# A change to a kernel

A Trainium2 kernel in raw Bass. Each change is traced through the code before it is run; then its result is given, and at the end why.

## The inputs

From the reference program:

~~~python
kernel_name = 'mk_seq_preln_d4_jaxref_r8_3e2077'
~~~

The reference program's inputs, by name, type and shape:

~~~text
L0_attn_x: float32 [16, 256, 128]
L0_attn_WQ: float32 [128, 128]
L0_attn_WK: float32 [128, 128]
L0_attn_WV: float32 [128, 128]
L0_attn_WO: float32 [128, 128]
L0_ffn_Wr: float32 [128, 8]
L0_ffn_br: float32 [8]
L0_ffn_W1: float32 [8, 128, 512]
L0_ffn_b1: float32 [8, 512]
L0_ffn_W2: float32 [8, 512, 128]
L0_ffn_b2: float32 [8, 128]
L1_attn_Wq: float32 [128, 128]
L1_attn_Wk: float32 [128, 128]
L1_attn_Wv: float32 [128, 128]
L1_attn_Wo: float32 [128, 128]
L1_ffn_g1: float32 [128]
L1_ffn_g2: float32 [128]
L1_ffn_Wq: float32 [128, 128]
L1_ffn_Wkc: float32 [32, 128]
L1_ffn_Wvc: float32 [32, 128]
L1_ffn_Wo: float32 [128, 128]
L1_ffn_Wr: float32 [8, 128]
L1_ffn_expert_bias: float32 [8]
L1_ffn_sW1: float32 [128, 128]
L1_ffn_sW2: float32 [128, 128]
L1_ffn_sW3: float32 [128, 128]
L1_ffn_eW1: float32 [8, 128, 128]
L1_ffn_eW2: float32 [8, 128, 128]
L1_ffn_eW3: float32 [8, 128, 128]
L2_attn_wqkv: float32 [128, 384]
L2_attn_wo: float32 [128, 128]
L2_ffn_n1_w: float32 [128]
L2_ffn_qkv_w: float32 [384, 128]
L2_ffn_o_w: float32 [128, 128]
L2_ffn_n2_w: float32 [128]
L2_ffn_gate_w: float32 [8, 128]
L2_ffn_up_w: float32 [512, 128]
L2_ffn_down_w: float32 [128, 512]
L3_attn_w_qkv: float32 [384, 128]
L3_attn_b_qkv: float32 [384]
L3_attn_w_out: float32 [128, 128]
L3_attn_b_out: float32 [128]
L3_ffn_qweights: int32 [6, 128, 128]
L3_ffn_scales: float32 [6, 128, 8]
L3_ffn_biases: float32 [6, 128]
L3_ffn_lora_a: float32 [6, 32, 128]
L3_ffn_lora_b: float32 [6, 128, 32]
L3_ffn_ln_gamma: float32 [3, 128]
L3_ffn_ln_beta: float32 [3, 128]
~~~

## The kernel

This version passes the check below. Parts that the changes do not touch are left out, as marked.

~~~python
from contextlib import ExitStack
import numpy as np
import concourse.bass as bass
from concourse import mybir
ALU = mybir.AluOpType
ACT = mybir.ActivationFunctionType
F32 = mybir.dt.float32
F32R = mybir.dt.float32r
BF16 = mybir.dt.bfloat16
U32 = mybir.dt.uint32
I32 = mybir.dt.int32
AX = mybir.AxisListType
P = 128
BATCH, SEQ = 16, 256
PAIR = 2
TOK = PAIR * SEQ
TILES = TOK // P
PASSES = BATCH // PAIR
HEADS, HD = 16, 8
GROUPS, QUAD = 4, 32
HPG = HEADS // GROUPS
V1 = HD + 1
V2 = 2 * V1
EXPERTS = 8
# ... lines 25 to 27 left out
MQH, MQD = 4, 32
MV1 = MQD + 1
BANKS = 4
# ... lines 31 to 38 left out
STAGES = {
# ... lines 40 to 53 left out
    "causal2": [("g", 1)] + HEADED,
    "mlp": [("g", 1), ("router", EXPERTS), ("up", FF0), ("down", FF0)],
    "arccos": [("q", P), ("k", P), ("v", P), ("o", P), ("bq", 1), ("bk", 1), ("bv", P), ("bo", 1)],
# ... lines 57 to 62 stand in the diff
        first, names = at, {}
        for name, width in parts:
            names[name] = (at, width)
# ... lines 66 to 68 left out
class Turn:
    def __init__(self, register, shift):
        self.register, self.shift = register, shift
    def count(self, per_pass, more):
        fixed = self.shift * per_pass + more
        return fixed if self.register is None else self.register * per_pass + fixed
class Signal:
    def __init__(self, sem, counts, ahead=0):
        self.sem, self.base, self.total, self.ahead = sem, {}, 0, ahead
        for stage in sorted(counts, key=ORDER.index):
            self.base[stage] = self.total
            self.total += counts[stage]
    def at(self, turn, stage, n=1):
        return turn.count(self.total, self.ahead + self.base[stage] + n)
    def before(self, turn):
        return turn.count(self.total, self.ahead)
ORDER = ["load", "causal0", "moe0", "causal1", "mqa", "moe1", "linear", "causal2", "mlp",
         "arccos", "qlora", "block0_in", "block0", "block1_in", "block1", "block2_in", "block2"]
CAUSAL = ("causal0", "causal1", "causal2")
# ... lines 88 to 106 stand in the diff
RESID = ["load", "causal0", "moe0", "causal1", "mqa", "moe1", "linear", "causal2", "mlp", "arccos",
         "block0_in", "block0", "block1_in", "block1", "block2_in", "block2"]
MROUNDS = PAIR * 3
MSETS = MROUNDS * 2
ESETS = PAIR * HPG
TRIOS = (3, 3, 2)
CSETS = GROUPS * len(TRIOS)
HEADW = SEQ + P
QSETS = PAIR * 2
UNITS = PAIR * 2
# ... lines 117 to 146 stand in the diff
    for half in halves:
        for _ in half:
            pass
# ... lines 150 to 183 stand in the diff
        self.wbc = self.qk
        self.v18 = sb("v18", [P, TILES, HEADS, V2])
        self.v9 = self.v18[:, :, :, 0:V1]
        if self.front:
            self.rden = sb("rden", [P, PAIR, 2 * MQH])
# ... lines 189 to 206 stand in the diff
        self.part_hi = scratch[:, 6 * TOK:7 * TOK]
        self.parts = {s: [parts[:, j * TOK:(j + 1) * TOK] for j in range(HPG)] for s in HEADED_STAGES}
        self.parts["arccos"] = [] if self.front else [self.y[:], self.z[:], self.sq[:], self.cen[:]]
# ... lines 210 to 216 left out
        self.gate = scratch[:, 5 * TOK:7 * TOK].rearrange("p (s t) -> p s t", s=2)
        self.lg, self.pr, self.t8, self.wtok = (sb(n, [P, TILES, EXPERTS]) for n in ("lg", "pr", "t8", "wtok"))
# ... lines 219 to 225 stand in the diff
        self.resid = signal("resid", {r: 1 for r in RESID}, ahead=1)
        self.norm_mean = signal("norm_mean", {n: 1 for n in centred})
# ... lines 228 to 238 left out
        self.q_ready = signal("q_ready", {s: 2 for s in HEADED_STAGES + ("arccos",)} | {"mqa": 1})
        self.k_ready = signal("k_ready", {s: 2 for s in HEADED_STAGES + ("arccos",)} | {"mqa": 1})
        self.v_ready = signal("v_ready", {s: 1 for s in ATTENTION})
        self.max_ps = signal("max_ps", {s: MSETS for s in CAUSAL} | {"mqa": 2 * TILES})
        self.max_done = signal("max_done", {s: MSETS for s in CAUSAL} | {"mqa": 2 * TILES})
        self.max_pair = signal("max_pair", {s: 1 for s in CAUSAL + ("mqa",)})
        self.negm_high = signal("negm_high", {s: 1 for s in CAUSAL + ("mqa",)})
        self.negm_ps = signal("negm_ps", {s: 1 for s in CAUSAL + ("mqa",)})
        self.negm_ready = signal("negm_ready", {s: 1 for s in CAUSAL + ("mqa",)})
        self.score_ps = signal("score_ps", {s: CSETS for s in CAUSAL} | {"linear": 2 * ESETS, "mqa": QSETS, "arccos": 2 * UNITS})
# ... lines 249 to 295 left out
        return self.z if stage in ("mqa", "causal2") else self.x
def build(nc, x_dram, w_dram, qw_dram, out_dram):
    cols, width = columns()
    with ExitStack() as ctx:
        def sb(name, shape, dt=F32):
            return ctx.enter_context(nc.sbuf_tensor(name, shape, dt))
        def sem(name):
# ... lines 303 to 336 stand in the diff
            src, _, centred, _, _, gain = NORMS[n]
            yield
            if centred:
                yield
                pe.wait_ge(*source(h, turn, n))
                nc.tensor.matmul(h.ps[:, centre_bank(n), :], C("centre"), h.buf[src][:], start=True, stop=True)\
                    .then_inc(h.norm_mean.sem, 1)
# ... lines 344 to 350 stand in the diff
            src, _, centred, eps, _, _ = NORMS[n]
            yield
# ... lines 353 to 356 left out
            else:
                yield
                act.wait_ge(*source(h, turn, n))
                nc.scalar.activation(h.sq[:], h.buf[src][:], ACT.Square).then_inc(h.norm_sq.sem, 1)
# ... lines 361 to 364 left out
            if n in TWICE:
                nc.scalar.activation(h.cen[:], h.ps[:, 1, :], ACT.Ln, scale=RMS_SCALE, bias=C("eps56")).then_inc(h.norm_ln.sem, 1)
                nc.scalar.activation(h.sq[:], h.ps[:, 1, :], ACT.Ln, bias=C(eps)).then_inc(h.norm_ln.sem, 1)
# ... lines 368 to 370 left out
            else:
                nc.scalar.activation(h.sq[:], h.ps[:, 1, :], ACT.Ln, bias=C(eps)).then_inc(h.norm_ln.sem, 1)
# ... lines 373 to 375 left out
        def norm_dve(dve, h, turn, n):
            src, dst, centred, _, _, gain = NORMS[n]
            yield
# ... lines 379 to 389 stand in the diff
                centred_x = h.ps[:, centre_bank(n), :]
                nc.vector.scalar_tensor_tensor(out=h.buf[dst][:], in0=centred_x, scalar=W(gain, "g"), in1=h.cen[:],
# ... lines 392 to 395 left out
            elif centred:
                nc.vector.tensor_tensor(h.buf[dst][:], h.ps[:, centre_bank(n), :], h.sq[:], ALU.mult).then_inc(h.norm_out.sem, 1)
# ... lines 398 to 403 stand in the diff
            for t in range(TILES):
                last = nc.tensor.matmul(h.ps[:, bank, t * n:(t + 1) * n], h.xn[:, t * P:(t + 1) * P], w,
                                        start=True, stop=True)
# ... lines 407 to 413 stand in the diff
                    pe.wait_ge(h.norm_out.sem, h.norm_out.at(turn, s, 2))
                last = nc.tensor.matmul(h.ps[:, g, :], W(s, "q")[:, g * P:(g + 1) * P], h.xn[:], start=True, stop=True)
# ... lines 416 to 428 left out
        def high_act(act, ps, high, sign, done):
            nc.scalar.activation(high.bitcast(F32R), ps, ACT.Copy, scale=C(sign)).then_inc(done.sem, 1)
# ... lines 431 to 433 left out
        def headed_project_act(act, h, turn, s):
            for i, (ps_sig, sign, high) in enumerate(((h.q_ps, "q_sign", h.q_high), (h.k_ps, "k_sign", h.k_high))):
                yield
                for c in range(2):
                    two = slice(2 * c, 2 * c + 2)
                    yield
                    act.wait_ge(ps_sig.sem, ps_sig.at(turn, s, c + 1))
                    if s == "linear":
                        nc.scalar.activation(h.rect[:, two, :], h.ps[:, two, :], ACT.Relu).then_inc(h.rect_ready.sem, 1)
# ... lines 443 to 450 left out
            nc.scalar.activation(h.v18[:].rearrange("p t h (c d) -> p (t h) c d", c=2)[:, :, :, 0:HD],
                                 values.unsqueeze(2).broadcast_to([P, TILES * HEADS, 2, HD]), ACT.Copy).then_inc(h.v_ready.sem, 1)
# ... lines 453 to 458 left out
        def split_queries_dve(dve, h, turn, s, src):
            for c in range(2):
                two = slice(2 * c, 2 * c + 2)
# ... lines 462 to 464 left out
        def split_keys_dve(dve, h, turn, s, src):
            for c in range(2):
                two = slice(2 * c, 2 * c + 2)
# ... lines 468 to 470 left out
        def mset(m):
            b, part, js = m // 6, m // 2 % 3, slice(2 * (m % 2), 2 * (m % 2) + 2)
# ... lines 473 to 507 left out
        def max_dve(dve, h, turn, s):
            for m in range(MSETS):
                yield
                b, qt, keys, g0, ng, js = mset(m)
                yield
                dve.wait_ge(h.max_ps.sem, h.max_ps.at(turn, s, m + 1))
                into = max_columns(h, slice(2 * b + qt, 2 * b + qt + 1), 0)[:, 0, js, g0:g0 + ng]
                nc.vector.tensor_reduce(into, h.ps[:, js, :].rearrange("p j (g k) -> p j g k", k=keys),
                                        AX.X, ALU.max, negate=True).then_inc(h.max_done.sem, 1)
            yield from max_end_dve(dve, h, turn, s, MSETS)
# ... lines 518 to 526 left out
        def trio(e):
            g, i = e // len(TRIOS), e % len(TRIOS)
            first = sum(TRIOS[:i])
# ... lines 530 to 606 left out
        def linear_pv_pe(pe, h, turn, s, e):
# ... lines 608 to 616 left out
            for g in range(GROUPS):
                hd = HPG * g + j
                out = h.ps[rows(g, V2), 3, b * SEQ:(b + 1) * SEQ]
                first, second = h.v18[:, 2 * b, hd, :], h.v18[:, 2 * b + 1, hd, :]
# ... lines 621 to 676 left out
        def heads_out_pe(pe, h, turn, s):
            yield
            pe.wait_ge(h.part_ready.sem, h.part_ready.at(turn, s, UNITS if s == "arccos" else HPG))
            for bank, pick, done in ((1, "den", h.den_ps), (0, "dense", h.yT_ps)):
                for j in range(HPG):
                    if s == "arccos":
                        part, chosen = h.parts[s][j], C(pick)[:, j * P:(j + 1) * P]
                    else:
                        part, chosen = h.split_parts[:, j * TOK:(j + 1) * TOK], picks[pick][:, j * P:(j + 1) * P]
                    last = nc.tensor.matmul(h.ps[:, bank, :], chosen, part, start=(j == 0), stop=(j == HPG - 1))
                last.then_inc(done.sem, 1)
            yield
            pe.wait_ge(h.yT_ready.sem, h.yT_ready.at(turn, s))
            nc.tensor.matmul(h.ps[:, 1, :], W(s, "o"), h.xn[:], start=True, stop=True).then_inc(h.o_ps.sem, 1)
        def heads_out_act(act, h, turn, s):
# ... lines 692 to 696 left out
            if s == "linear":
                nc.scalar.activation(recip, h.ps[:, 1, :], ACT.Ln, bias=C("lin_eps")).then_inc(h.den_ln.sem, 1)
# ... lines 699 to 703 left out
        def heads_out_dve(dve, h, turn, s):
# ... lines 705 to 707 left out
            nc.vector.tensor_tensor(h.xn[:], h.ps[:, 0, :], h.recip[s], ALU.mult).then_inc(h.yT_ready.sem, 1)
            yield from residual_dve(dve, h, turn, s)
        def residual_dve(dve, h, turn, s):
# ... lines 711 to 713 left out
            if s == "arccos":
                nc.vector.scalar_tensor_tensor(out=r[:], in0=h.ps[:, 1, :], scalar=W(s, "bo"), in1=r[:],
                                               op0=ALU.add, op1=ALU.add).then_inc(h.resid.sem, 1)
            else:
                nc.vector.tensor_tensor(r[:], r[:], h.ps[:, 1, :], ALU.add).then_inc(h.resid.sem, 1)
# ... lines 719 to 761 left out
        def mqa_out_pe(pe, h, turn, s):
# ... lines 763 to 769 left out
            nc.tensor.matmul(h.ps[:, 1, :], W(s, "o"), h.xn[:], start=True, stop=True).then_inc(h.o_ps.sem, 1)
        def mqa_out_act(act, h, turn, s):
            yield
            act.wait_ge(h.yT_ps.sem, h.yT_ps.at(turn, s))
# ... lines 774 to 780 stand in the diff
            values_pe(h, 2, W(s, "v"), MQD)
            for m in range(TILES):
# ... lines 783 to 857 left out
        def mqa_dve(dve, h, turn, s):
# ... lines 859 to 871 left out
                yield
                yield from mqa_norm_dve(dve, h, turn, s, b)
# ... lines 874 to 880 stand in the diff
            values_pe(h, 2, W(s, "v"), P)
            yield
            for i, (bank, square) in enumerate(((3, h.sq), (0, h.cen))):
                yield
                pe.wait_ge(h.arc_sq.sem, h.arc_sq.at(turn, s, i + 1))
                nc.tensor.matmul(h.ps[:, bank, :], C("blk8"), square[:], start=True, stop=True).then_inc(h.arc_norm_ps.sem, 1)
# ... lines 887 to 938 left out
        def arccos_act(act, h, turn, s):
# ... lines 940 to 956 left out
            for i, (sign, high) in enumerate((("q_sign", h.q_high), ("k_sign", h.k_high))):
                yield
                for c in range(2):
                    two = slice(2 * c, 2 * c + 2)
# ... lines 961 to 965 left out
            for u in range(UNITS):
                cosines = h.cosines[:, u % 2, :]
# ... lines 968 to 980 left out
        def arccos_sums_dve(dve, h, turn, s, u):
            yield
            dve.wait_ge(h.arc_pass.sem, h.arc_pass.at(turn, s, ARC_STEPS * (u + 1)))
            for kt in range(2):
                nc.vector.tensor_reduce(
                    h.nsum[:, kt, :].rearrange("p (g2 j) -> p j g2", g2=2),
                    h.cosines[:, u % 2, kt * 4 * TOK:(kt + 1) * 4 * TOK].rearrange("p (j g2 q) -> p j g2 q", g2=2, q=SEQ),
                    AX.X, ALU.add).then_inc(h.nsum_step.sem, 1)
# ... lines 989 to 999 left out
        def arccos_dve(dve, h, turn, s):
            yield
            dve.wait_ge(h.v_ps.sem, h.v_ps.at(turn, s))
            nc.vector.tensor_tensor(h.v9[:, :, :, 0:HD].rearrange("p t h d -> p (t h) d"),
                                    h.ps[:, 2, :].rearrange("p (h d) -> p h d", d=HD),
                                    W(s, "bv").unsqueeze(1).broadcast_to([P, TILES, P])
                                    .rearrange("p t (h d) -> p t h d", d=HD), ALU.add).then_inc(h.v_ready.sem, 1)
# ... lines 1007 to 1039 left out
                if 0 < u <= UNITS:
                    yield
            yield from heads_out_dve(dve, h, turn, s)
# ... lines 1043 to 1049 stand in the diff
            last.then_inc(h.logits_ps.sem, 1)
            if s == "moe0":
                yield
# ... lines 1053 to 1075 left out
        def router_act(act, h, turn, s):
# ... lines 1077 to 1091 left out
            else:
                yield
                act.wait_ge(h.wbc_ps.sem, h.wbc_ps.at(turn, s))
                nc.scalar.activation(h.wbc[:, 0:BANKS, :], h.ps[:], ACT.Copy).then_inc(h.wbc_ready.sem, 1)
        def router_dve(dve, h, turn, s):
            n = 0
            def step(ins, then_max=False):
# ... lines 1099 to 1102 left out
                if then_max:
                    dve.sem_inc(wait_carrier)
# ... lines 1105 to 1126 left out
            first, second = t8[:, :, 0:1], t8[:, :, 1:2]
# ... lines 1128 to 1166 left out
        def moe0_pe(pe, h, turn, s):
            yield from router_pe(pe, h, turn, s)
            w1, w2 = W(s, "w1"), W(s, "w2")
            for f in range(FSETS + 1):
# ... lines 1171 to 1181 left out
                if f > 0:
                    e, part = (f - 1) // 2, (f - 1) % 2
# ... lines 1184 to 1204 left out
        def moe0_dve(dve, h, turn, s):
            yield from router_dve(dve, h, turn, s)
            for e in range(EXPERTS):
# ... lines 1208 to 1214 left out
                nc.vector.scalar_tensor_tensor(out=h.tmp, in0=h.ps[:, 2 + e % 2, :], scalar=W(s, "b2")[:, e:e + 1],
                                               in1=h.wbc[:, e, :], op0=ALU.add, op1=ALU.mult).then_inc(h.ffn_taken.sem, 1)
# ... lines 1217 to 1219 left out
                nc.vector.tensor_tensor(h.x[:], h.x[:], h.tmp, ALU.add).then_inc(done.sem, 1)
# ... lines 1221 to 1249 left out
        def moe1_dve(dve, h, turn, s):
            yield from router_dve(dve, h, turn, s)
            for e in range(EXPERTS + 2):
# ... lines 1253 to 1262 left out
                if e > 0:
# ... lines 1264 to 1273 left out
                    yield
                    dve.wait_ge(h.ffn_taken.sem, h.ffn_taken.at(turn, s, f + 1))
# ... lines 1276 to 1283 stand in the diff
                yield
                if f > 0:
# ... lines 1286 to 1308 left out
        def mlp_dve(dve, h, turn, s):
# ... lines 1310 to 1316 left out
            nc.vector.tensor_tensor(h.z[:], h.z[:], h.tmp, ALU.add).then_inc(h.ffn_added.sem, 1)
            yield
            dve.wait_ge(h.ffn_added.sem, h.ffn_added.at(turn, s))
            nc.vector.tensor_tensor(h.x[:], h.x[:], h.z[:], ALU.add).then_inc(h.resid.sem, 1)
        def block_pe(pe, h, turn, s):
            i = int(s[-1])
            yield
            if i == 0:
                yield
                pe.wait_ge(h.norm_out.sem, h.norm_out.at(turn, "qlora"))
            else:
                pe.wait_ge(h.resid.sem, h.resid.at(turn, f"block{i - 1}"))
# ... lines 1329 to 1335 left out
        def block_act(act, h, turn, s):
# ... lines 1337 to 1342 left out
            nc.scalar.activation(h.sq[:], h.xn[:], ACT.Gelu, scale=W("qlora", "gamma")[:, i:i + 1],
                                 bias=W("qlora", "beta")[:, i:i + 1]).then_inc(h.gelu_ready.sem, 1)
        def block_dve(dve, h, turn, s):
# ... lines 1346 to 1349 left out
            nc.vector.tensor_scalar(h.y[:], h.ps[:, 2, :], bias[:, 2 * i:2 * i + 1], None, ALU.add).then_inc(h.resid.sem, 1)
# ... lines 1351 to 1354 left out
            nc.vector.scalar_tensor_tensor(out=out[:], in0=h.ps[:, 3, :], scalar=bias[:, 2 * i + 1:2 * i + 2],
                                           in1=h.z[:], op0=ALU.add, op1=ALU.add).then_inc(done.sem, 1)
            if i == 2:
                yield
                dve.wait_ge(h.lin_sum.sem, h.lin_sum.at(turn, s))
                nc.vector.tensor_tensor(h.z[:], h.x[:], h.y[:], ALU.add).then_inc(h.resid.sem, 1)
# ... lines 1361 to 1364 left out
            in_table[0] = name
        def run(eng, runs, stage_of, before_back=None):
# ... lines 1367 to 1431 stand in the diff
            pe.wait_ge(consts_ready, CONSTS)
            run(pe, PE_RUNS, {"norm": norm_pe, "causal": headed_pe, "linear": headed_pe, "mqa": mqa_pe, "moe0": moe0_pe,
                     "moe1": moe1_pe, "mlp": mlp_pe, "arccos": arccos_pe, "block": block_pe}, lora_pe)
        @block.scalar
        def _(act):
            act.wait_ge(loaded["const"], 16)
            act.wait_ge(consts_ready, CONSTS)
            run(act, ACT_RUNS, {"norm": norm_act, "causal": headed_act, "linear": headed_act, "mqa": mqa_act, "moe0": moe0_act,
# ... lines 1440 to 1446 stand in the diff
            dve.wait_ge(loaded["lora"], 16)
# ... lines 1448 to 1454 stand in the diff
            dve.wait_ge(loaded["const"], 16)
            dve.wait_ge(loaded["masks"], 16)
            nc.vector.tensor_copy(ident_bf[:], C("ident")).then_inc(consts_ready, 1)
            nc.vector.tensor_copy(mask_q[:], W("masks", "mask_q")).then_inc(consts_ready, 1)
            nc.vector.tensor_copy(before_bf[:], W("masks", "before")).then_inc(consts_ready, 1)
            nc.vector.tensor_copy(max_rows[:], C("max_rows")).then_inc(consts_ready, 1)
# ... lines 1461 to 1468 stand in the diff
    p = np.arange(P)
    head, dim = p // HD, p % HD
# ... lines 1471 to 1473 left out
    den = np.zeros((P, HPG, P), np.float32)
    for first in (0, V1):
        den[QUAD * (head // HPG) + first + HD, head % HPG, p] = 1.0
    dense = np.zeros((P, HPG, P), np.float32)
    for first in (0, V1):
# ... lines 1479 to 1487 left out
    return {"ident": np.eye(P, dtype=np.float32), "blk8": (head[:, None] == head[None, :]).astype(np.float32),
# ... lines 1489 to 1494 left out
            "iota": np.tile(np.arange(EXPERTS, dtype=np.float32), (P, 1)), "eps5": col(1e-5), "eps6": col(1e-6), "eps56": col(1e-11),
            "half": col(0.5), "one": col(1.0), "ln1024": col(np.log(1024.0)), "lin_eps": col(LIN_EPS), "den": den.reshape(P, -1), "dense": dense.reshape(P, -1)}
def _quadrants(w, rows_first):
    heads = w.reshape(P, HPG, GROUPS, HD).transpose(0, 2, 1, 3) if rows_first else w.reshape(P, GROUPS, HPG, HD)
    return np.tile(heads[:, :, :, None, :], (1, 1, 1, QUAD // HD, 1)).reshape(P, GROUPS * P)
# ... lines 1500 to 1506 left out
def kernel(**inputs):
# ... lines 1508 to 1516 left out
    both = {n: np.concatenate([a[f"L1_ffn_e{n}"], a[f"L1_ffn_s{n}"][None]], 0) for n in ("W1", "W2", "W3")}
    parts = {
# ... lines 1519 to 1524 left out
        "mqa": {"g": a["L1_ffn_g1"][:, None], "q": a["L1_ffn_Wq"].T, "k": np.tile(a["L1_ffn_Wkc"].T, (1, MQH)),
# ... lines 1526 to 1545 left out
    args.append(nc.dram_tensor("out_dram", (P, BATCH * SEQ), F32, kind="ExternalOutput").ap())
# ... lines 1547 to 1550 left out
~~~

## The check

Each version is built for the chip and then run in the instruction-level simulator with its race detector on. The run must end, and the outputs must be finite and agree with the reference within bounds. A version can fail by a data race, a semaphore race, a deadlock, NaN or inf, wrong values, a read of memory that it has not written, or a refusal by the build. The simulator fills memory that was never written with NaN and refuses most reads of bytes that still belong to an earlier tile.

## Change 1, to the kernel above

~~~diff
--- before.py
+++ after.py
@@ -57,6 +57,8 @@
     "qlora": [("bias", 6), ("gamma", 3), ("beta", 3)],
 }
 ONCE = ("masks", "lora")
+LOADS = {"const": ("const",), "masks": ("masks",), "first": ("causal0",), "moe0": ("moe0",), "front": ("causal1", "mqa", "moe1"),
+         "lora": ("lora",), "back": ("qlora", "linear"), "late": ("causal2", "mlp", "arccos")}
 def columns():
     out, at = {}, 0
     for stage, parts in STAGES.items():
@@ -88,19 +90,19 @@
 HEADED_STAGES = ("causal0", "causal1", "linear", "causal2")
 ATTENTION = HEADED_STAGES + ("mqa", "arccos")
 NORMS = {
-    "causal0": ("x", "xn", True, "eps5", ("resid", "load"), None),
-    "moe0": ("x", "xn", True, "eps5", ("resid", "causal0"), None),
-    "causal1": ("x", "xn", True, "eps5", ("resid", "moe0"), None),
-    "mqa": ("x", "xn", True, "eps5", ("resid", "causal1"), "mqa"),
-    "moe1": ("z", "xn", False, "eps6", ("resid", "mqa"), "moe1"),
-    "linear": ("x", "xn", True, "eps5", ("handed", "moe1"), None),
-    "causal2": ("x", "xn", True, "eps5", ("resid", "linear"), "causal2"),
-    "mlp": ("z", "xn", False, "eps6", ("resid", "causal2"), "mlp"),
-    "arccos": ("x", "xn", True, "eps5", ("resid", "mlp"), None),
-    "qlora": ("x", "z", True, "eps5", ("resid", "arccos"), None),
-    "block0": ("y", "xn", True, "eps5", ("resid", "block0_in"), None),
-    "block1": ("y", "xn", True, "eps5", ("resid", "block1_in"), None),
-    "block2": ("y", "xn", True, "eps5", ("resid", "block2_in"), None),
+    "causal0": ("x", "xn", True, "eps5", "load", None),
+    "moe0": ("x", "xn", True, "eps5", "causal0", None),
+    "causal1": ("x", "xn", True, "eps5", "moe0", None),
+    "mqa": ("x", "xn", True, "eps5", "causal1", "mqa"),
+    "moe1": ("z", "xn", False, "eps6", "mqa", "moe1"),
+    "linear": ("x", "xn", True, "eps5", "load", None),
+    "causal2": ("x", "xn", True, "eps5", "linear", "causal2"),
+    "mlp": ("z", "xn", False, "eps6", "causal2", "mlp"),
+    "arccos": ("x", "xn", True, "eps5", "mlp", None),
+    "qlora": ("x", "z", True, "eps5", "arccos", None),
+    "block0": ("y", "xn", True, "eps5", "block0_in", None),
+    "block1": ("y", "xn", True, "eps5", "block1_in", None),
+    "block2": ("y", "xn", True, "eps5", "block2_in", None),
 }
 TWICE = ("mqa", "causal2")
 RMS_SCALE = 1.0 + 1e-6
@@ -117,30 +119,19 @@
 UHEADS = HEADS // 2
 ARC_STEPS = 6
 FSETS = EXPERTS * 2
-PE_RUNS = (
-    1, 2, 1, 1, 1, 2, 2, 2, 2, 1, 2, 2, 2, 10, 1, 8, 1, 8, 1, 3, 3, 1, 2, 2, 2, 3, 2, 2, 1, 1, 1, 1, 1, 2, 2, 2,
-    1, 1, 1, 1, 1, 1, 1, 1, 1, 1, 1, 2, 2, 2, 1, 3, 2, 1, 2, 2, 1, 2, 1, 2, 1, 2, 1, 2, 2, 2, 1, 2, 1, 2, 2, 2,
-    1, 1, 1, 4, 1, 2, 2, 3, 1, 1, 2, 2, 2, 3, 1, 4, 1, 1, 1, 1, 2, 3, 1, 1, 2, 1, 1, 1, 2, 2, 1, 2, 2, 2, 1, 14,
-    3, 1, 2, 1, 2, 2, 1, 1, 1, 2, 2, 2, 1, 1, 1, 1, 4, 1, 2, 2, 2, 1, 1, 1, 5, 3, 2, 1, 1, 1, 4, 1, 70,
-)
-ACT_RUNS = (
-    1, 3, 2, 3, 3, 5, 3, 4, 2, 1, 1, 22, 2, 3, 2, 1, 2, 2, 14, 2, 2, 2, 2, 2, 1, 2, 2, 5, 2, 5, 2, 2, 3, 5, 2,
-    2, 3, 2, 1, 7, 2, 4, 7, 5, 4, 3, 4, 2, 4, 3, 4, 7, 5, 3, 3, 3, 4, 3, 12, 28, 15, 3, 2, 2, 3, 3, 4, 2, 1, 3,
-    1, 9, 2, 2, 2, 3, 2, 1, 72,
-)
-DVE_RUNS = (
-    1, 1, 1, 2, 2, 3, 3, 2, 3, 1, 4, 4, 2, 3, 2, 4, 4, 1, 4, 1, 4, 3, 4, 3, 2, 12, 2, 18, 2, 2, 2, 4, 4, 2, 3,
-    1, 2, 1, 1, 3, 2, 3, 2, 4, 2, 4, 2, 7, 2, 3, 1, 1, 1, 1, 1, 2, 1, 26, 2, 2, 3, 2, 2, 1, 1, 2, 5, 1, 4, 1, 4,
-    2, 10, 1, 5, 1, 1, 2, 2, 3, 74,
-)
+REGION = 67392
+PE_RUNS = {"fronts": (), "both": (0, 9999), "backs": ()}
+ACT_RUNS = {"fronts": (), "both": (0, 9999), "backs": ()}
+DVE_RUNS = {"fronts": (), "both": (0, 9999), "backs": ()}
 FRONT = [("norm", "causal0"), ("causal", "causal0"), ("norm", "moe0"), ("moe0", "moe0"), ("norm", "causal1"),
          ("causal", "causal1"), ("norm", "mqa"), ("mqa", "mqa"), ("norm", "moe1"), ("moe1", "moe1")]
 BACK = [("norm", "linear"), ("linear", "linear"), ("norm", "causal2"), ("causal", "causal2"),
         ("norm", "mlp"), ("mlp", "mlp"), ("norm", "arccos"), ("arccos", "arccos"), ("norm", "qlora"),
         ("block", "block0"), ("block", "block1"), ("block", "block2")]
 def weave(runs, halves):
-    for half in halves:
-        next(half)
+    if runs:
+        for half in halves:
+            next(half)
     for i, steps in enumerate(runs):
         for _ in range(steps):
             next(halves[i % 2], None)
@@ -150,34 +141,48 @@
 def in_turn(parts, turn, stage_of):
     for kind, name in parts:
         yield from stage_of[kind](turn, name)
+class Region:
+    def __init__(self, nc, ctx, name, size):
+        self.nc, self.ctx, self.name, self.size = nc, ctx, name, size
+        ctx.enter_context(nc.sbuf_tensor(f"{name}_region", [P, size // 4], F32))
+        self.base = nc.sbuf_base - size
+        self.ps = ctx.enter_context(nc.psum_tensor(f"{name}_ps", [P, BANKS, 512], F32))
+        self.sems, self.spent = {}, {}
+    def sem(self, sig):
+        if sig not in self.sems:
+            self.sems[sig] = self.ctx.enter_context(self.nc.semaphore(f"{self.name}_{sig}"))
+        return self.sems[sig]
 class Half:
-    def __init__(self, nc, ctx, name, parts):
-        stages = {n for _, n in parts} | {f"block{i}_in" for i in range(3)} | {"load"}
-        self.front = parts is FRONT
+    def __init__(self, region, name, parts, passes):
+        nc = region.nc
+        stages = {n for _, n in parts} | {"load"}
+        self.front, self.region, self.passes = parts is FRONT, region, passes
         if not self.front:
-            stages -= {"load"}
-        else:
-            stages -= {f"block{i}_in" for i in range(3)}
+            stages |= {f"block{i}_in" for i in range(3)}
         norms = [n for kind, n in parts if kind == "norm"] + [n for kind, n in parts if kind == "block"]
-        def sb(buf, shape, dt=F32):
-            return ctx.enter_context(nc.sbuf_tensor(f"{name}_{buf}", shape, dt))
+        def sb(buf, shape, dt=F32, size=4):
+            out = nc.alloc_sbuf_tensor_at(f"{name}_{buf}", shape, dt, offset=region.base + used[0])
+            used[1] = used[0]
+            used[0] += -(-size * int(np.prod(shape[1:])) // 32) * 32
+            assert used[0] <= region.size
+            return out
         def rounded(buf, shape, first=0):
-            return nc.alloc_sbuf_tensor_at(f"{name}_{buf}", shape, F32R, offset=last_at[0] + 4 * first)
-        def at_last(buf, shape):
-            out = sb(buf, shape)
-            last_at[0] = nc.sbuf_base - 4 * int(np.prod(shape[1:]))
-            return out
-        last_at = [0]
+            return nc.alloc_sbuf_tensor_at(f"{name}_{buf}", shape, F32R, offset=region.base + used[1] + 4 * first)
+        used = [0, 0]
         def signal(sig, counts, ahead=0):
             mine = {s: n for s, n in counts.items() if s in stages}
-            return Signal(ctx.enter_context(nc.semaphore(f"{name}_{sig}")), mine, ahead) if mine else None
-        self.ps = ctx.enter_context(nc.psum_tensor(f"{name}_ps", [P, BANKS, 512], F32))
+            if not mine:
+                return None
+            out = Signal(region.sem(sig), mine, region.spent.get(sig, ahead))
+            region.spent[sig] = out.ahead + passes * out.total
+            return out
+        self.ps = region.ps
         self.x = sb("x", [P, TOK])
         self.z = sb("z", [P, TOK])
         self.xn = sb("xn", [P, TOK])
         self.cen = sb("cen", [P, TOK])
         self.sq = sb("sq", [P, TOK])
-        self.qk = at_last("qk", [P, 2 * GROUPS, TOK])
+        self.qk = sb("qk", [P, 2 * GROUPS, TOK])
         qkr = rounded("qkr", [P, 2 * GROUPS, TOK])
         self.q4, self.k4 = self.qk[:, 0:GROUPS, :], self.qk[:, GROUPS:, :]
         self.q4r, self.k4r = qkr[:, 0:GROUPS, :], qkr[:, GROUPS:, :]
@@ -189,18 +194,17 @@
             self.v33 = sb("v33", [P, TILES, MV1])
             self.xin = sb("xin", [P, TOK])
             scratch = sb("scratch", [P, 7 * TOK])
-            parts = at_last("parts", [P, HPG * TOK])
+            parts = sb("parts", [P, HPG * TOK])
             self.split_parts = rounded("split_parts", [P, HPG * TOK])
             self.negm, self.maxTr = sb("negm", [P, TILES, P]), sb("maxTr", [P, TOK], F32R)
             self.ytok = scratch[:, 6 * TOK:7 * TOK].rearrange("p (t c) -> p t c", t=TILES)
         else:
             self.vs = sb("vs", [P, 2, UHEADS, V1])
             self.nsum = sb("nsum", [P, 2, UHEADS])
-            scratch = at_last("cosines", [P, 2 * 2 * UHEADS * SEQ])
+            scratch = sb("cosines", [P, 2 * 2 * UHEADS * SEQ])
             self.cosines = scratch[:, :].rearrange("p (u c) -> p u c", u=2)
             self.maxTr = rounded("maxTr", [P, TOK], 13 * TOK)
             self.split_parts = rounded("split_parts", [P, HPG * TOK], 8 * TOK)
-            self.scratch = scratch
             parts = scratch[:, 8 * TOK:12 * TOK]
             self.negm = scratch[:, 12 * TOK:13 * TOK].rearrange("p (t c) -> p t c", t=TILES)
             self.y = sb("y", [P, TOK])
@@ -219,7 +223,7 @@
         if self.front:
             self.ixf, self.oh1, self.oh2, self.ohs = (sb(n, [P, TILES, EXPERTS]) for n in ("ixf", "oh1", "oh2", "ohs"))
             self.ix = sb("ix", [P, TILES, EXPERTS], U32)
-            self.ohs_bf = sb("ohs_bf", [P, TILES, EXPERTS], BF16)
+            self.ohs_bf = sb("ohs_bf", [P, TILES, EXPERTS], BF16, 2)
         self.s1, self.s2, self.s3, self.s4 = (sb(n, [P, TILES, 1]) for n in ("s1", "s2", "s3", "s4"))
         self.buf = {"x": self.x, "z": self.z, "xn": self.xn, "y": None if self.front else self.y}
         centred = [n for n in norms if NORMS[n][2]]
@@ -303,34 +307,47 @@
             return ctx.enter_context(nc.semaphore(name))
         skip = cols["const"][0]
         wts = sb("wts", [P, width - skip])
+        wts_base = nc.sbuf_base - 4 * (width - skip)
+        picks = {}
+        for n in ("den", "dense"):
+            first = cols["const"][2][n][0] - skip
+            picks[n] = nc.alloc_sbuf_tensor_at(f"picks_{n}", [P, HPG * P], F32R, offset=wts_base + 4 * first)
         weff = sb("weff", [P, 6 * P])
+        weff_int = nc.alloc_sbuf_tensor_at("weff_int", [P, 6 * P], I32, offset=nc.sbuf_base - 4 * 6 * P)
         ident_bf, mask_q, before_bf, ones_bf = (
             sb(n, [P, P], BF16) for n in ("ident_bf", "mask_q", "before_bf", "ones_bf"))
-        zero_bf = sb("zero_bf", [P, 1], BF16)
+        zero_bf, spare = sb("zero_bf", [P, 1], BF16), sb("spare", [P, 1])
         max_rows = sb("max_rows", [P, GROUPS], F32R)
-        picks = {n: sb(f"picks_{n}", [P, HPG * P], F32R) for n in ("den", "dense")}
-        front, back = Half(nc, ctx, "front", FRONT), Half(nc, ctx, "back", BACK)
-        once = back.scratch[:, 0:skip]
-        qint = back.scratch[:, skip:skip + 6 * P].bitcast(I32)
+        handed = [sb(f"handed{i}", [P, TOK]) for i in range(2)]
+        one, two = Region(nc, ctx, "one", REGION), Region(nc, ctx, "two", REGION)
+        one_front, two_front = Half(one, "front", FRONT, PASSES - 1), Half(two, "front2", FRONT, 1)
+        two_back, one_back = Half(two, "back", BACK, PASSES - 1), Half(one, "back2", BACK, 1)
+        def once_at(s):
+            first = cols["arccos" if s == "masks" else "causal2"][0] - skip
+            return wts[:, first:first + cols[s][1] - cols[s][0]]
         def W(stage, name):
             at, n = cols[stage][2][name]
-            return once[:, at:at + n] if stage in ONCE else wts[:, at - skip:at - skip + n]
+            if stage in ONCE:
+                return once_at(stage)[:, at - cols[stage][0]:at - cols[stage][0] + n]
+            return wts[:, at - skip:at - skip + n]
         def C(name):
             return W("const", name)
-        loaded = {s: sem(f"loaded_{s}") for s in STAGES}
+        loaded = {g: sem(f"loaded_{g}") for g in LOADS}
+        group = {s: g for g, stages in LOADS.items() for s in stages}
         qint_loaded = sem("qint_loaded")
         consts_ready = sem("consts_ready")
         wait_carrier = sem("wait_carrier")
         dequant_step = sem("dequant_step")
         lora_ps = sem("lora_ps")
         weff_ready = sem("weff_ready")
-        xin_loaded = sem("xin_loaded")
+        xin_loaded = {one_front: sem("xin_loaded"), two_front: sem("xin2_loaded")}
+        moved = sem("moved")
         out_stored = sem("out_stored")
+        def weights_of(s):
+            return loaded[group[s]], 16 * len(LOADS[group[s]])
         block = ctx.enter_context(nc.Block())
         def source(h, turn, n):
-            kind, after = NORMS[n][4]
-            sig = {"resid": h.resid, "handed": front.resid}[kind]
-            return sig.sem, sig.at(turn, after)
+            return h.resid.sem, h.resid.at(turn, NORMS[n][4])
         def centre_bank(n):
             return 3 if n in TWICE else 0
         def norm_pe(pe, h, turn, n):
@@ -344,7 +361,7 @@
             yield
             if gain:
                 yield
-                pe.wait_ge(loaded[gain], 16)
+                pe.wait_ge(*weights_of(gain))
             pe.wait_ge(h.norm_sq.sem, h.norm_sq.at(turn, n))
             nc.tensor.matmul(h.ps[:, 1, :], C("mean"), h.sq[:], start=True, stop=True).then_inc(h.norm_var.sem, 1)
         def norm_act(act, h, turn, n):
@@ -379,11 +396,13 @@
             if n == "causal0":
                 yield
                 dve.wait_ge(h.resid.sem, h.resid.before(turn))
-                dve.wait_ge(xin_loaded, turn.count(16, 16))
+                dve.wait_ge(xin_loaded[h], turn.count(16, 16))
                 nc.vector.tensor_copy(h.x[:], h.xin[:]).then_inc(h.resid.sem, 1)
-            if n == "causal2":
+            if n == "causal2" and h is two_back:
                 yield
                 dve.wait_ge(out_stored, turn.count(16, 16))
+            if n == "linear":
+                yield from take_over_dve(dve, h, turn)
             yield
             dve.wait_ge(h.norm_rstd.sem, h.norm_rstd.at(turn, n))
             if n in TWICE:
@@ -398,6 +417,21 @@
             else:
                 nc.vector.scalar_tensor_tensor(out=h.buf[dst][:], in0=h.buf[src][:], scalar=W(gain, "g"), in1=h.sq[:],
                                                op0=ALU.mult, op1=ALU.mult).then_inc(h.norm_out.sem, 1)
+        def take_over_dve(dve, h, turn):
+            yield
+            dve.wait_ge(h.resid.sem, h.resid.before(turn))
+            dve.wait_ge(two_front.resid.sem, two_front.resid.at(Turn(None, 0), "moe1"))
+            if h is one_back:
+                dve.wait_ge(one_front.resid.sem, one_front.resid.at(Turn(None, PASSES - 2), "moe1"))
+                nc.vector.tensor_copy(h.x[:], handed[1][:]).then_inc(h.resid.sem, 1)
+                return
+            dve.wait_ge(one_front.resid.sem, one_front.resid.at(turn, "moe1"))
+            dve.wait_ge(moved, turn.count(1, 1))
+            nc.vector.tensor_copy(h.x[:], handed[0][:]).then_inc(h.resid.sem, 1)
+            if turn.register is not None:
+                yield
+                dve.wait_ge(h.resid.sem, h.resid.at(turn, "load"))
+                nc.vector.tensor_copy(handed[0][:], handed[1][:]).then_inc(moved, 1)
         def rows(j, n):
             return slice(QUAD * j, QUAD * j + n)
         def values_pe(h, bank, w, n):
@@ -407,7 +441,7 @@
             last.then_inc(h.v_ps.sem, 1)
         def headed_project_pe(pe, h, turn, s):
             yield
-            pe.wait_ge(loaded[s], 16)
+            pe.wait_ge(*weights_of(s))
             pe.wait_ge(h.norm_out.sem, h.norm_out.at(turn, s))
             for g in range(GROUPS):
                 if g == centre_bank(s) and s in TWICE:
@@ -774,7 +808,7 @@
             nc.scalar.activation(h.xn[:], h.ps[:, 0, :], ACT.Copy).then_inc(h.yT_ready.sem, 1)
         def mqa_pe(pe, h, turn, s):
             yield
-            pe.wait_ge(loaded[s], 16)
+            pe.wait_ge(*weights_of(s))
             pe.wait_ge(h.norm_out.sem, h.norm_out.at(turn, s))
             nc.tensor.matmul(h.ps[:, 0, :], W(s, "q"), h.xn[:], start=True, stop=True).then_inc(h.q_ps.sem, 1)
             nc.tensor.matmul(h.ps[:, 1, :], W(s, "k"), h.xn[:], start=True, stop=True).then_inc(h.k_ps.sem, 1)
@@ -874,7 +908,7 @@
             yield from residual_dve(dve, h, turn, s)
         def arccos_pe(pe, h, turn, s):
             yield
-            pe.wait_ge(loaded[s], 16)
+            pe.wait_ge(*weights_of(s))
             pe.wait_ge(h.norm_out.sem, h.norm_out.at(turn, s))
             nc.tensor.matmul(h.ps[:, 0, :], W(s, "q"), h.xn[:], start=True, stop=True).then_inc(h.q_ps.sem, 1)
             nc.tensor.matmul(h.ps[:, 1, :], W(s, "k"), h.xn[:], start=True, stop=True).then_inc(h.k_ps.sem, 1)
@@ -1043,7 +1077,7 @@
         def router_pe(pe, h, turn, s):
             yield
             pe.wait_ge(h.norm_out.sem, h.norm_out.at(turn, s))
-            pe.wait_ge(loaded[s], 16)
+            pe.wait_ge(*weights_of(s))
             for t in range(TILES):
                 last = nc.tensor.matmul(h.ps[:, 0, t * EXPERTS:(t + 1) * EXPERTS], h.xn[:, t * P:(t + 1) * P],
                                         W(s, "router"), start=True, stop=True)
@@ -1276,8 +1310,10 @@
                     nc.vector.tensor_tensor(h.z[:], h.z[:], h.tmp, ALU.add).then_inc(h.ffn_added.sem, 1)
             yield
             dve.wait_ge(h.ffn_added.sem, h.ffn_added.at(turn, s, EXPERTS + 1))
-            dve.wait_ge(back.resid.sem, back.resid.before(turn))
-            nc.vector.tensor_tensor(back.x[:], h.x[:], h.z[:], ALU.add).then_inc(h.resid.sem, 1)
+            into = handed[0] if h is one_front and turn.register is None else handed[1]
+            if turn.register is not None:
+                dve.wait_ge(moved, turn.count(1, 1))
+            nc.vector.tensor_tensor(into[:], h.x[:], h.z[:], ALU.add).then_inc(h.resid.sem, 1)
         def mlp_pe(pe, h, turn, s):
             yield from router_pe(pe, h, turn, s)
             for f in range(3):
@@ -1367,65 +1403,70 @@
             def half(h, parts, turn):
                 return in_turn(parts, turn, {kind: lambda t, s, f=f: f(eng, h, t, s) for kind, f in stage_of.items()})
             table(None)
-            weave((), [half(front, FRONT, Turn(None, 0))])
+            weave(runs["fronts"], [half(one_front, FRONT, Turn(None, 0)), half(two_front, FRONT, Turn(None, 0))])
             table(None)
             if before_back:
                 before_back(eng)
-            with eng.Fori(0, PASSES - 1) as i:
-                weave(runs, [half(front, FRONT, Turn(i, 1)), half(back, BACK, Turn(i, 0))])
+            with eng.Fori(0, PASSES - 2) as i:
+                weave(runs["both"], [half(one_front, FRONT, Turn(i, 1)), half(two_back, BACK, Turn(i, 0))])
             table(None)
-            weave((), [half(back, BACK, Turn(None, PASSES - 1))])
+            weave(runs["backs"], [half(two_back, BACK, Turn(None, PASSES - 2)), half(one_back, BACK, Turn(None, 0))])
         @block.sync
         def _(sp):
             def load(s):
                 first, end, _ = cols[s]
-                into = once[:, first:end] if s in ONCE else wts[:, first - skip:end - skip]
-                sp.dma_start(into, w_dram[:, first:end]).then_inc(loaded[s], 16)
+                into = once_at(s) if s in ONCE else wts[:, first - skip:end - skip]
+                sp.dma_start(into, w_dram[:, first:end]).then_inc(loaded[group[s]], 16)
             def load_x(p, tokens):
                 if not isinstance(p, Turn):
                     p = Turn(None, p)
-                sp.wait_ge(front.resid.sem, front.resid.at(p, "load"))
+                sp.wait_ge(one_front.resid.sem, one_front.resid.at(p, "load"))
                 sp.sem_inc(wait_carrier)
-                sp.dma_start(front.xin[:], x_dram[:, tokens]).then_inc(xin_loaded, 16)
-            def store(p, tokens):
-                sp.wait_ge(back.resid.sem, back.resid.at(p, "block2"))
+                sp.dma_start(one_front.xin[:], x_dram[:, tokens]).then_inc(xin_loaded[one_front], 16)
+            def store(h, p, tokens):
+                sp.wait_ge(h.resid.sem, h.resid.at(p, "block2"))
                 sp.sem_inc(wait_carrier)
-                sp.dma_start(out_dram[:, tokens], back.z[:]).then_inc(out_stored, 16)
+                sp.dma_start(out_dram[:, tokens], h.z[:]).then_inc(out_stored, 16)
             load("const")
             load("masks")
-            sp.dma_start(front.xin[:], x_dram[:, 0:TOK]).then_inc(xin_loaded, 16)
+            sp.dma_start(one_front.xin[:], x_dram[:, 0:TOK]).then_inc(xin_loaded[one_front], 16)
+            sp.dma_start(two_front.xin[:], x_dram[:, TOK:2 * TOK]).then_inc(xin_loaded[two_front], 16)
             for s in ("causal0", "moe0", "causal1", "mqa", "moe1"):
                 load(s)
-            load_x(0, slice(TOK, 2 * TOK))
+            load_x(0, slice(2 * TOK, 3 * TOK))
             load("lora")
-            sp.dma_start(qint, qw_dram).then_inc(qint_loaded, 16)
-            for s in ("qlora", "linear", "causal2", "mlp", "arccos"):
+            sp.dma_start(weff_int[:], qw_dram).then_inc(qint_loaded, 16)
+            for s in ("qlora", "linear"):
                 load(s)
-            with sp.Fori(0, PASSES - 2) as i:
-                load_x(Turn(i, 1), bass.ds(i * TOK + 2 * TOK, TOK))
-                store(Turn(i, 0), bass.ds(i * TOK, TOK))
-            for p in range(PASSES - 2, PASSES):
-                store(Turn(None, p), slice(p * TOK, (p + 1) * TOK))
+            sp.wait_ge(weff_ready, 1)
+            sp.sem_inc(wait_carrier)
+            for s in ("causal2", "mlp", "arccos"):
+                load(s)
+            with sp.Fori(0, PASSES - 3) as i:
+                load_x(Turn(i, 1), bass.ds(i * TOK + 3 * TOK, TOK))
+                store(two_back, Turn(i, 0), bass.ds(i * TOK, TOK))
+            for p in range(PASSES - 3, PASSES - 1):
+                store(two_back, Turn(None, p), slice(p * TOK, (p + 1) * TOK))
+            store(one_back, Turn(None, 0), slice((PASSES - 1) * TOK, PASSES * TOK))
             sp.wait_ge(out_stored, (PASSES + 1) * 16)
         @block.gpsimd
         def _(pool):
-            nc.gpsimd.memset(front.v18[:], 1.0).then_inc(consts_ready, 1)
-            nc.gpsimd.memset(back.v18[:], 1.0).then_inc(consts_ready, 1)
+            for h in (one_front, two_front):
+                nc.gpsimd.memset(h.v18[:], 1.0).then_inc(consts_ready, 1)
+                nc.gpsimd.memset(h.negm[:], 0.0).then_inc(consts_ready, 1)
+                nc.gpsimd.memset(h.v33[:], 1.0).then_inc(consts_ready, 1)
             nc.gpsimd.memset(zero_bf[:], 0.0).then_inc(consts_ready, 1)
-            nc.gpsimd.memset(front.negm[:], 0.0).then_inc(consts_ready, 1)
-            nc.gpsimd.memset(back.negm, 0.0).then_inc(consts_ready, 1)
-            nc.gpsimd.memset(front.v33[:], 1.0).then_inc(consts_ready, 1)
-            nc.gpsimd.memset(back.z[:], 0.0).then_inc(out_stored, 16)
-        CONSTS = 13
+            nc.gpsimd.memset(spare[:], 0.0).then_inc(out_stored, 16)
+        CONSTS = 14
         def lora_pe(pe):
             pe.wait_ge(loaded["lora"], 16)
             for i in range(6):
-                last = nc.tensor.matmul(back.ps[:, i // 4, i % 4 * P:(i % 4 + 1) * P],
+                last = nc.tensor.matmul(two_back.ps[:, i // 4, i % 4 * P:(i % 4 + 1) * P],
                                         W("lora", "la")[0:RANK, i * P:(i + 1) * P],
                                         W("lora", "lb")[0:RANK, i * P:(i + 1) * P], start=True, stop=True)
             last.then_inc(lora_ps, 1)
             pe.wait_ge(weff_ready, 1)
-            pe.wait_ge(loaded["qlora"], 16)
+            pe.wait_ge(*weights_of("qlora"))
         @block.tensor
         def _(pe):
             pe.wait_ge(loaded["const"], 16)
@@ -1440,7 +1481,7 @@
                       "moe1": moe1_act, "mlp": mlp_act, "arccos": arccos_act, "block": block_act})
         def dequant_dve(dve):
             dve.wait_ge(qint_loaded, 16)
-            nc.vector.tensor_copy(weff[:], qint).then_inc(dequant_step, 1)
+            nc.vector.tensor_copy(weff[:], weff_int[:]).then_inc(dequant_step, 1)
             dve.wait_ge(dequant_step, 1)
             nc.vector.tensor_scalar(weff[:], weff[:], 1.0 / 7.5, -1.0, ALU.mult, ALU.add).then_inc(dequant_step, 1)
             dve.wait_ge(dequant_step, 2)
@@ -1448,7 +1489,7 @@
             nc.vector.tensor_tensor(weff[:], weff[:], W("lora", "scale"), ALU.mult).then_inc(dequant_step, 1)
             dve.wait_ge(dequant_step, 3)
             dve.wait_ge(lora_ps, 1)
-            nc.vector.tensor_tensor(weff[:], weff[:], back.ps[:, 0:2, :].rearrange("p a b -> p (a b)")[:, 0:6 * P], ALU.add)\
+            nc.vector.tensor_tensor(weff[:], weff[:], two_back.ps[:, 0:2, :].rearrange("p a b -> p (a b)")[:, 0:6 * P], ALU.add)\
                 .then_inc(weff_ready, 1)
         @block.vector
         def _(dve):
@@ -1461,8 +1502,9 @@
             nc.vector.tensor_copy(ones_bf[:], W("masks", "ones")).then_inc(consts_ready, 1)
             for name in picks:
                 nc.vector.tensor_copy(picks[name][:], C(name)).then_inc(consts_ready, 1)
-            nc.vector.memset(front.x[:], 0.0).then_inc(front.resid.sem, 1)
-            nc.vector.memset(back.x[:], 0.0).then_inc(back.resid.sem, 1)
+            for h in (one_front, two_front):
+                nc.vector.memset(h.x[:], 0.0).then_inc(h.resid.sem, 1)
+            nc.vector.memset(handed[1][:], 0.0).then_inc(moved, 1)
             run(dve, DVE_RUNS, {"norm": norm_dve, "causal": headed_dve, "linear": headed_dve, "mqa": mqa_dve, "moe0": moe0_dve,
                       "moe1": moe1_dve, "mlp": mlp_dve, "arccos": arccos_dve, "block": block_dve}, dequant_dve)
 def _constants():
~~~

### Trace

1. The hunks in order.
- `LOADS` groups the weight DMAs onto eight semaphores.
- `NORMS`: the source is a stage of `h.resid`; "linear" follows "load".
- `REGION = 67392`; the run tables become `fronts`, `both`, `backs`; `weave` skips priming for empty `runs`.
- `Region` owns one SBUF range, one PSUM tensor and shared semaphores; `Half` places buffers at offsets, and `signal` chains `ahead` through `region.spent`.
- `build`: `picks` alias `wts`, `weff_int` aliases `weff`, `handed[0..1]` are new, four halves share two regions, `once_at` parks masks over arccos weights and lora over causal2 weights.
- `source`, `weights_of` and `xin_loaded[h]` replace old waits; the `out_stored` wait is limited to `two_back`; `take_over_dve` is new; moe1 ends into `handed`.
- `run`: two fronts, 6 loop trips, two backs.
- Sync: new loads and stores, late weights after `weff_ready`.
- GpSimd: memsets on fronts only, `CONSTS = 14`.
- Dequantisation in place; Vector start memsets, `moved`.

2. `CONSTS`. GpSimd gives 2 × 3 + `zero_bf` = 7. Vector gives five printed copies and two picks = 7. The sum 14 agrees.

3. Grouped loads. "front" holds three DMAs and `weights_of` waits for 48, "back" 32, "late" 48. Each is the full total of its semaphore, so all data has landed. "lora" and "masks" hold one DMA each and the waits for 16 stand.

4. `once_at`. Can the late DMAs overwrite masks or lora too early? Sync runs `sp.wait_ge(weff_ready, 1)` first. The `weff_ready` instruction follows `dequant_step` 3, after the read of `W("lora", "scale")`, and `lora_ps`, after the lora matmuls, which the Trainium skill (PSUM — Partial Sum Buffer) says complete in program order. `lora_ps` comes from TensorE, which passed `consts_ready` 14, so the mask copies are done. Whether lora fits under the late columns depends on `STAGES` lines that are left out. The in-place copies `picks[name] <- C(name)` and `weff <- weff_int` cover identical elements on both sides.

5. `resid` in region one. `one_front`: ahead 1, total 6 (load, causal0, moe0, causal1, mqa, moe1), 7 passes, spent 1 + 42 = 43. `one_back`: ahead 43, total 11 (load, four stages, six block entries). Its `before` is 43, and `one_front.resid.at(Turn(None, 6), "moe1")` = 36 + 1 + 5 + 1 = 43. They agree. Region two: `two_front` spent 7; `two_back.before` on trip 0 is 7, on trip i 7 + 11i.

6. `moved`. The memset makes it 1. Trip i: moe1 waits i + 2, since `Turn(i, 1).count(1, 1)` is i + 2; the take-over waits i + 1, copies `handed[0]` into `x`, waits its own "load", copies `handed[1]` into `handed[0]` and raises `moved` to i + 2.

7. Does trip 0 deadlock on that? `weave((0, 9999), ...)` primes each half to its first `yield`, gives the front 0 steps and the back 9999, then drains the front. The back is therefore issued wholly before the front on every engine, and `moved` reaches i + 2 before moe1 asks for it. The back's wait `one_front.resid.at(Turn(i, 0), "moe1")` is 6i + 7, raised by the prologue (i = 0) or the previous trip. In `norm_dve` the take-over copy is issued before the `norm_rstd` wait, and TensorE's source wait is on that copy. No cycle forms.

8. Data order. Prologue: pair 0 goes to `handed[0]`, pair 1 to `handed[1]`. Trip 0: back takes pair 0, pair 1 moves, front puts pair 2 in `handed[1]`. Trip 5: back takes pair 5, pair 6 moves, front puts pair 7 in `handed[1]`. The epilogue gives `two_back` pair 6 and `one_back` pair 7. Stores match: loop i = 0..4, then p = 5, 6, then tokens of pair 7. `load_x` brings pairs 2 to 7; `xin_loaded[one_front]` ends at 112 = 6·16 + 16.

9. Accesses to `handed`. The read of `handed[1]` on trip i follows the waits on `two_front` moe1 and `one_front` moe1, its writers. The write of `handed[0]` waits "load", the completion of its reader. The memset of `handed[1]` raises `moved`, but the prologue has `turn.register is None` and skips that wait; `two_front`'s moe1 write follows on the same engine with many waited instructions between, none printed as waiting on `moved`. It is a same-engine write after write, possible to flag, not certain.

10. Region size. Front bytes: five 2048 buffers 10240, `qk` 16384, `v18` 4608, `rden` 64, `v33` 528 rounded to 544, `xin` 2048, scratch 14336, `parts` 8192, `negm` and `maxTr` 4096, running total 60512, then about 1350 for router buffers: near 61900. Back bytes: 10240 + 16384 + 4608 + 576 + 64 + 32768 + 2048 + 512 + 128 = 67328, 64 under 67392, with lines 210 to 216 left out. The whole SBUF total cannot be formed without the `wts` width.

11. Removed block: `memset(back.v18, 1.0)`. In both layouts `v18` follows x, z, xn, cen, sq, qk, at offset 26624. The front's memset gives the ones, and writers touch only `0:HD` of each 9 columns. The back inherits them.

12. Removed block: `memset(back.negm, 0.0)`. Back scratch starts at 31232 + 576 + 64 = 31872, so `negm` lies at 31872 + 24576 = 56448 to 58496. Front offsets: scratch 33888, `parts` 48224 to 56416, `negm` 56416 to 58464, `maxTr` from 58464. The back's `negm` overlays the front's `negm`, shifted by 8 floats, with its last 32 bytes in `maxTr`. The bytes are written and finite, under other names. Back scratch is 16·TOK floats and `cosines` spans all of it, so in the passing code arccos overwrote `negm` on every pass: zeros were never needed, only finite contents. The lines reading `negm` are left out.

13. Is `one_back` ordered after `one_front`'s use of the region? Its `x` copy waits resid 43, the last front instruction; TensorE and ScalarE start from that copy's "load" increment. The last `xin` DMA was consumed at resid "load". `two_back` closes likewise at 7. `lora_pe` writes `two_back.ps` banks 0 and 1, which `two_front`'s moe1 used, waiting only on `loaded["lora"]`; whether TensorE waited on the last readers of those banks lies in moe1 lines left out.

14. `out_stored`. The `spare` memset gives 16; pass p of `two_back` waits 16p + 16, store p − 1. In the loop a later store is issued only after that wait is passed: store p needs block2 of pass p. Store 6 and the `one_back` store can be in flight together, but only the final wait for 144 follows. For pass 6 the wait is 112, met by the memset and stores 0 to 5 alone. `one_back.z` has no earlier store.

15. Weighing. Counts, hand-over order and stores agree and no deadlock appears. Open are `lora_pe` into region two's banks, the unwaited `handed[1]` memset, and aliased names, none a fault certain from printed lines. The riskiest new traced access is the late weight load over masks and lora, closed by `sp.wait_ge(weff_ready, 1)`. A pass is forecast, a data race being the likeliest alternative.

Verdict before the run: it passes the check (chance of passing: 57 in 100).

### Result

The version read memory that it had not written, or went out of bounds.

~~~text
RuntimeError: Attempt to read data for sbuf tensor back_v18_119 (id: 89) accessed memory that's potentially conflicting with
  - front2_v18_89 (line 164, 
~~~

## Trying a fix

The message, cut after "line 164,", refuses a read of `back_v18_119` (id: 89) on bytes of `front2_v18_89`. `two_front` and `two_back` put `v18` at offset 26624 of one region. The change dropped `memset(back.v18, 1.0)`; later back writers fill only `0:HD`, so the ones columns still belong to the front. Step 11's inheritance is therefore refused. `one_back` repeats it, and so likely does `negm`. The `picks` aliases are the same slip: the copies take over bytes of `wts` that arccos reads through `C(pick)`. Each back must write its own `v18` and `negm` after its front's last moe1 and before its "load". A start memset would collide with the front; `dequant_dve` and the `one_back` branch run once each, at the right time. Arccos can read the `picks` name.

~~~diff
--- before.py
+++ after.py
@@ -338,4 +338,5 @@
         consts_ready = sem("consts_ready")
         wait_carrier = sem("wait_carrier")
+        refilled = sem("refilled")
         dequant_step = sem("dequant_step")
         lora_ps = sem("lora_ps")
@@ -418,4 +419,8 @@
                 nc.vector.scalar_tensor_tensor(out=h.buf[dst][:], in0=h.buf[src][:], scalar=W(gain, "g"), in1=h.sq[:],
                                                op0=ALU.mult, op1=ALU.mult).then_inc(h.norm_out.sem, 1)
+        def refill_dve(dve, h, count):
+            nc.vector.memset(h.v18[:], 1.0).then_inc(refilled, 1)
+            nc.vector.memset(h.negm, 0.0).then_inc(refilled, 1)
+            dve.wait_ge(refilled, count)
         def take_over_dve(dve, h, turn):
             yield
@@ -424,4 +429,5 @@
             if h is one_back:
                 dve.wait_ge(one_front.resid.sem, one_front.resid.at(Turn(None, PASSES - 2), "moe1"))
+                refill_dve(dve, h, 4)
                 nc.vector.tensor_copy(h.x[:], handed[1][:]).then_inc(h.resid.sem, 1)
                 return
@@ -715,5 +721,5 @@
                 for j in range(HPG):
                     if s == "arccos":
-                        part, chosen = h.parts[s][j], C(pick)[:, j * P:(j + 1) * P]
+                        part, chosen = h.parts[s][j], picks[pick][:, j * P:(j + 1) * P].bitcast(F32)
                     else:
                         part, chosen = h.split_parts[:, j * TOK:(j + 1) * TOK], picks[pick][:, j * P:(j + 1) * P]
@@ -1481,4 +1487,6 @@
                       "moe1": moe1_act, "mlp": mlp_act, "arccos": arccos_act, "block": block_act})
         def dequant_dve(dve):
+            dve.wait_ge(two_front.resid.sem, two_front.resid.at(Turn(None, 0), "moe1"))
+            refill_dve(dve, two_back, 2)
             dve.wait_ge(qint_loaded, 16)
             nc.vector.tensor_copy(weff[:], weff_int[:]).then_inc(dequant_step, 1)
~~~

Both backs now own their ones and a finite `negm`. The memsets follow resid 7 and 43, and `refilled` reaches 2 and then 4 before the `x` copies, whose "load" counts release the other engines. No buffer is added, only one semaphore. The float32 view of `picks` keeps the 0 and 1 values. Risks that remain are another inherited byte in left-out lines, the `lora_pe` banks and the `handed[1]` memset; a pass is somewhat likelier than not. Chance of passing: 66 in 100.

The patched version passed the check.

The pass confirms the `v18` ownership cure; the patched version was not run on a chip. "Each back must write its own `v18` and `negm`" is too strong: one tensor shared by both halves would also do for `v18`, and neither the `negm` memset nor the `picks` view was tested alone. Dequantisation now waits for `two_front`'s last moe1. `lora_pe` could take that wait too.

## Why change 1 failed

The deciding rule comes from the check: most reads of bytes that still belong to an earlier tile are refused, whatever they hold. Before the change, `nc.gpsimd.memset(back.v18[:], 1.0)` wrote the whole tensor under the back's own name, on bytes that no other half used. The reading instruction is not named; likely it is the matmul on `h.v18[:, 2 * b, hd, :]` in `linear_pv_pe`.

By the printed code a chip would read the memset's 1.0 at those addresses, so for this read only the checker objects (not run). The `v18` memsets of the patch then write values that the ones columns already hold: they quiet the check and change nothing that a chip would read there.

The trace in hindsight. Step 11 visited the place and closed it wrongly: "The back inherits them." Its offset and its values are right. It assumed that the same address is enough, and did not ask under which name the bytes were written. `sb` names each tensor `f"{name}_{buf}"`, and the memset loop covers `(one_front, two_front)` only. With the check's stated refusal, this foretold the refused read from printed lines.

Step 12 noted "written and finite, under other names" for `negm` and let it stand; its readers are left out. The patched version adds a memset for both backs, but no run shows that it was needed. Step 15 listed "aliased names" as open, "none a fault certain from printed lines", which is false for `v18`. The `lora_pe` banks and the `handed[1]` memset are unchanged in the patched version, which passed.

To carry over. When a change places two named tensors on the same SBUF bytes, list the bytes that the later tensor's own writers skip and check whether a reader takes them under the later name; equal addresses and right values do not satisfy the simulator.
